# A change to a kernel

A Trainium2 kernel in Tile for eight cores. Each change is traced through the code before it is run; then its result is given, and at the end why.

## The inputs

From the reference program:

~~~python
kernel_name = 'mk_vit_tower_d2_tok_img1024_r4_e45bf7'
~~~

The reference program's inputs, by name, type and shape, before any split over the cores:

~~~text
x: bfloat16 [32, 3, 96, 96]
L0_tok_W_lin: bfloat16 [256, 768]
L0_tok_b_lin: bfloat16 [256]
L0_tok_class_token: bfloat16 [1, 1, 256]
L0_tok_position_embeddings: bfloat16 [1, 37, 256]
L0_attn_wq: bfloat16 [16, 64, 256]
L0_attn_wk: bfloat16 [16, 64, 256]
L0_attn_wv: bfloat16 [16, 64, 256]
L0_attn_wo: bfloat16 [256, 1024]
L0_ffn_w1: bfloat16 [256, 1024]
L0_ffn_b1: bfloat16 [1024]
L0_ffn_w2: bfloat16 [1024, 256]
L0_ffn_b2: bfloat16 [256]
L1_attn_Wq: bfloat16 [256, 1024]
L1_attn_Wk: bfloat16 [256, 1024]
L1_attn_Wv: bfloat16 [256, 1024]
L1_attn_Wo: bfloat16 [1024, 256]
L1_attn_bo: bfloat16 [256]
L1_ffn_gate_weight: bfloat16 [8, 256]
L1_ffn_w1: bfloat16 [8, 1024, 256]
L1_ffn_b1: bfloat16 [8, 1024]
L1_ffn_w2: bfloat16 [8, 256, 1024]
L1_ffn_b2: bfloat16 [8, 256]
~~~

## The kernel

This version passes the check below. Parts that the changes do not touch are left out, as marked.

~~~python
import numpy as np
import ml_dtypes
import concourse.bass as bass
from concourse import mybir
BF = mybir.dt.bfloat16
F16 = mybir.dt.float16
F32 = mybir.dt.float32
ALU = mybir.AluOpType
ACTF = mybir.ActivationFunctionType
AX = mybir.AxisListType
RG = [list(range(8))]
CORES = ("core_a", "core_b", "hbm")
NT = 148
S = 37
NEG = -8.0e9
KSEL = 9472 - 6144 + 1
NIT = 5
MAGIC = 49152.0
MAGIC4 = 3145728.0
GRPF = ((0, 2), (2, 3), (5, 3))
BACT = (0,)
FILL = (6, 8, 2, 2, 2, 6, 8, 6, 3, 2, 3)
GRP3 = ((0, 3), (3, 3), (6, 2))
def input_shard_spec():
    return {
        "x": (CORES, None, None, None),
        "L0_attn_wq": (CORES, None, None),
        "L0_attn_wk": (CORES, None, None),
        "L0_attn_wv": (CORES, None, None),
        "L0_attn_wo": (None, CORES),
        "L1_ffn_w1": (CORES, None, None),
        "L1_ffn_w2": (CORES, None, None),
    }
def _bf(a):
    return np.ascontiguousarray(a).astype(ml_dtypes.bfloat16)
def _consts():
    ident = np.eye(128, dtype=np.float32)
# ... lines 38 to 41 left out
    masks = np.zeros((128, 37), np.float32)
    par2 = np.zeros((128, 2), np.float32)
    for b in (0, 64):
        for q in range(37):
            masks[b + q, q + 1:] = NEG
            par2[b + q, b // 64] = 1.0
    tsel = np.zeros((8, 8, NT), np.float32)
    for j in range(8):
        tsel[j, j, :] = 1.0
    f32c = np.zeros((128, 16 + NIT), np.float32)
    for p in range(128):
        f32c[p, p // 8] = 1.0
    for i in range(NIT):
        f32c[:, 16 + i] = (np.arange(128) // 8 + 1) * 2.0 / 17.0 ** (i + 1)
    return dict(
        c0=_bf(np.concatenate([ident, np.pad(selpos, ((0, 89), (0, 0))), masks, par2], axis=1)),
        tsel=_bf(tsel.reshape(8, -1)), f32c=f32c)
def kernel(tc, ins, outs):
    nc = tc.nc
    ET = mybir.EngineType
    with tc.manual_schedule(engines={ET.PE, ET.DVE, ET.Activation}):
        _body(tc, nc, ins, outs)
def _body(tc, nc, ins, outs):
    out = outs[0]
    K = _consts()
    dr = {n: nc.inline_tensor(a, name="kc_" + n) for n, a in K.items()}
    with tc.sbuf_pool(name="sb", bufs=1) as sb:
        def T(shape, dt, name):
            return sb.tile(shape, dt, name=name)
        cmA = tc.sbuf_pool(name="sbA", bufs=1)
        sbA = cmA.__enter__()
        def TA(shape, dt, name):
            return sbA.tile(shape, dt, name=name)
        warm = T([1, 4], F32, "warm")
# ... lines 76 to 82 left out
        V_ = nc.vector
        A_ = nc.scalar
# ... lines 85 to 87 left out
        A_.dma_start(out=c0[:], in_=dr["c0"][:, :])
        nc.sync.dma_start(out=xr[:], in_=ins["x"].rearrange("b c (hp p) w -> (b c hp) (p w)", p=16))
        A_.dma_start(out=wsn[:, 1, :], in_=ins["L0_attn_wk"].rearrange("h e d -> (h e) d"))
# ... lines 91 to 97 left out
        ident = c0[:, 0:128]
        selpos = c0[:, 128:202]
        masks = c0[:, 202:239]
        par2 = c0[:, 239:241]
        e1n = TA([128, 8, 256], BF, "e1n")
        e2n = T([128, 2, 1024], BF, "e2n")
        fw1 = T([128, 2, 1024], BF, "fw1")
        fw2 = T([128, 8, 256], BF, "fw2")
        XT = TA([128, 6, NT], BF, "XT")
# ... lines 107 to 111 left out
        onesh = T([128, 128], F16, "onesh")
        nc.gpsimd.memset(onesh[:], 1.0)
        bm4 = T([128, 3], F32, "bm4")
# ... lines 115 to 120 left out
        QT = T([128, 8, 176], BF, "QT")
        KT = T([128, 8, 176], BF, "KT")
# ... lines 123 to 125 left out
        PT = [T([128, 8, 2, 64], BF, f"PT{i}") for i in range(2)]
# ... lines 127 to 129 left out
        tsel = T([128, 8, NT], BF, "tsel")
        nc.gpsimd.memset(tsel[:], 0.0)
        fb1 = T([128, 128], BF, "fb1")
        nc.gpsimd.memset(fb1[:], 0.0)
        eb1 = T([128, 8, 128], BF, "eb1")
        nc.gpsimd.memset(eb1[:], 0.0)
        rows = T([1, 2, 256], BF, "rows")
        gw = T([8, 256], BF, "gw")
        eb2 = T([8, 256], BF, "eb2")
        fcst = T([128, 16 + NIT], F32, "fcst")
        grp = fcst[:, 0:16]
        w1l = [T([128, 2, 1024], BF, "L1" + n) for n in ("Wq", "Wk", "Wv")]
        wo1 = T([128, 8, 256], BF, "L1Wo")
        def later_loads():
            L = nc.sync.dma_start
            for t in (e1n[0:1, 0, 0:1], e2n[0:1, 0, 0:1], fw1[0:1, 0, 0:1], fw2[0:1, 0, 0:1]):
                V_.memset(t, 0.0)
            L(out=e1n[:], in_=ins["L1_ffn_w1"][0].rearrange("(t p) d -> p t d", p=128))
            L(out=fw1[:], in_=ins["L0_ffn_w1"].rearrange("(t p) d -> p t d", p=128))
            L(out=e2n[:], in_=ins["L1_ffn_w2"][0].rearrange("(t p) d -> p t d", p=128))
            L(out=tsel[0:8].rearrange("p a b -> p (a b)"), in_=dr["tsel"][:, :])
            L(out=fb1[0:8, :], in_=ins["L0_ffn_b1"].rearrange("(t p) -> t p", p=128))
            L(out=rows[:, 0, :], in_=ins["L0_ffn_b2"][:].unsqueeze(0))
            L(out=fw2[:], in_=ins["L0_ffn_w2"].rearrange("(t p) d -> p t d", p=128))
            L(out=gw[:], in_=ins["L1_ffn_gate_weight"][:, :])
            for n, t in zip(("Wq", "Wk", "Wv"), w1l):
                L(out=t[:], in_=ins["L1_attn_" + n].rearrange("(t p) d -> p t d", p=128))
            L(out=wo1[:], in_=ins["L1_attn_Wo"].rearrange("(t p) d -> p t d", p=128))
            L(out=rows[:, 1, :], in_=ins["L1_attn_bo"][:].unsqueeze(0))
            L(out=eb1[0:8, :, :], in_=ins["L1_ffn_b1"].rearrange("e (t p) -> t e p", p=128))
            L(out=fcst[:], in_=dr["f32c"][:, :])
            L(out=eb2[:], in_=ins["L1_ffn_b2"][:, :])
        wlT = T([128, 6, 256], BF, "wlT")
        wsT = T([128, 1024], BF, "wsT")
# ... lines 164 to 168 left out
        E2 = T([128, 8, 2048], BF, "E2")
# ... lines 170 to 175 left out
        V = [T([128, 16, 65], BF, f"V{t}") for t in range(2)]
# ... lines 177 to 183 left out
        OT = [[T([128, 4, 74], BF, f"OT{t}{i}") for i in range(2)] for t in range(2)]
        Lraw = T([8, NT], F32, "Lraw")
        Ln = T([128, NT], F32, "Ln")
        Lall = T([128, 8, NT], F32, "Lall")
# ... lines 188 to 196 left out
        invB = T([128, 1], F32, "invB")
        def cp(eng, o, i):
            if eng is A_:
                A_.copy(o, i)
            else:
                eng.tensor_copy(o, i)
        with tc.psum_pool(name="pd", bufs=1) as pd:
          scr = pd.tile([128, 512], F32, name="scr")
          def fill(n, w=512):
              for _ in range(n):
                  nc.tensor.matmul(scr[:, 0:w], lhsT=wide[:, 0:128], rhs=wide[:, 0:w], start=True, stop=True, skip_group_check=True)
          with tc.psum_pool(name="pp", bufs=7) as pp:
            def PS(name="ps"):
                return pp.tile([128, 512], F32, tag="ps", name=name)
            def PSB(name="psb"):
                return pp.tile([128, 1024], BF, tag="ps", name=name)
# ... lines 213 to 253 left out
            for t in range(2):
                o = h0[t][0:74, 0:256]
                for ft in range(6):
                    nc.tensor.matmul(o, lhsT=XT[:, ft, 74 * t:74 * t + 74], rhs=wlT[:, ft, :], start=False, stop=(ft == 5))
            def ln_stats(t, src):
                V_.bn_stats(st[t][:], src)
                V_.bn_aggr(mv[t][:], st[t][:])
                V_.tensor_scalar(ve[t][:], mv[t][:, 1:2], 1e-5, None, op0=ALU.add)
                nc.gpsimd.tensor_tensor(rstd[t][:], ve[t][:], mhalf[0:74, :], op=ALU.pow)
            def ln_finish(srcs, pad=False):
                p = PSB()
                for t in range(2):
                    V_.tensor_scalar(xn[t][:], srcs[t], mv[t][:, 0:1], rstd[t][:], op0=ALU.subtract, op1=ALU.mult)
                    for k in range(2):
                        nc.tensor.transpose(p[:, k * NT + t * 74:k * NT + t * 74 + 74], xn[t][:, k * 128:(k + 1) * 128], ident[0:74, 0:74])
                V_.tensor_copy(xnT[:, :, :], p[:, 0:2 * NT].rearrange("p (k n) -> p k n", k=2))
                if pad:
                    A_.copy(xnP[:, :, :, 0:37], p[:, 0:2 * NT].rearrange("p (k i s) -> p k i s", k=2, i=4))
            def attention(l, wq, wk, wv, wo, bo, mid):
                for g, (t0, n) in enumerate(GRP3):
                    for wt, dst, eng in ((wq, QT, A_), (wk, KT, V_)):
                        p = PS()
                        for j in range(n):
                            for k in range(2):
                                nc.tensor.matmul(p[:, j * NT:(j + 1) * NT], lhsT=wt(k, t0 + j), rhs=xnT[:, k, :], start=(k == 0), stop=(k == 1))
                        cp(eng, dst[:, t0:t0 + n, 0:NT], p[:, 0:n * NT].rearrange("p (a b) -> p a b", a=n))
                def vproj(pair, n, eng):
                    p = PS("pv")
                    for k in range(2):
                        nc.tensor.matmul(p[:, :], lhsT=xnP[:, k, 2 * pair:2 * pair + 2, :].rearrange("p a b -> p (a b)"), rhs=wv(k, n), start=(k == 0), stop=(k == 1))
                    cp(eng, V[pair][:, n * 8:n * 8 + 8, 0:64], p[:, :].rearrange("p (h e) -> p h e", h=8))
                def scores(pair):
                    ps = []
                    for ip in range(2):
                        img = pair * 2 + ip
                        p = PS("psc")
                        pv3 = p[:, 0:296].rearrange("p (a b) -> p a b", a=8)
                        if l == 0:
                            nc.tensor.matmul(pv3, lhsT=ident, rhs=masks.unsqueeze(1).to_broadcast([128, 8, 37]), start=True, stop=False, skip_group_check=True)
                        for par in range(2):
                            b = par * 64
                            for hp in range(8):
                                nc.tensor.matmul(p[b:b + 64, hp * 37:hp * 37 + 37], lhsT=QT[b:b + 64, hp, img * 37:img * 37 + 64],
                                                 rhs=KT[b:b + 64, hp, img * 37:img * 37 + 37], start=(l == 1 and hp == 0), stop=False, skip_group_check=True)
                        V_.tensor_reduce(negm[:, img, :], pv3, axis=AX.X, op=ALU.max, negate=True)
                        ps.append(pv3)
                    return ps
                def soft(pair, ps):
                    for ip in range(2):
                        nc.tensor.matmul(ps[ip], lhsT=ident, rhs=negm[:, pair * 2 + ip, :].unsqueeze(2).to_broadcast([128, 8, 37]), start=False, stop=True, skip_group_check=True)
                        A_.activation(Pm[pair][:, :, ip, 0:37], ps[ip], ACTF.Exp, scale=0.125)
                def ptr(pair, eng):
                    p = PSB("ppt")
                    for hp in range(8):
                        nc.tensor.transpose(p[:, hp * 128:hp * 128 + 128], Pm[pair][:, hp, :, :].rearrange("p a b -> p (a b)"), ident)
                    cp(eng, PT[pair][:, :, :, 0:37], p[:, :].rearrange("p (h i q) -> p h i q", h=8, i=2)[:, :, :, 0:37])
                def pv(pair):
                    work = []
                    for h0_, n in ((0, 4), (4, 6), (10, 6)):
                        pso = PS("pso")
                        pv3 = pso[:, 0:n * 65].rearrange("p (h e) -> p h e", h=n)
                        for ip in range(2):
                            b = ip * 64
                            for j in range(n):
                                hd = h0_ + j
                                nc.tensor.matmul(pso[b:b + 64, j * 65:j * 65 + 65], lhsT=PT[pair][b:b + 37, hd // 2, hd % 2, :], rhs=V[pair][b:b + 37, hd, :],
                                                 start=True, stop=True, skip_group_check=True)
                        if h0_ == 0:
                            A_.copy(Og[pair][:], pv3)
                            pv3 = Og[pair][:]
                        work.append((h0_, n, pv3))
                    o3 = On[pair][:].rearrange("p a b c -> p (a b) c")
                    def rec(i):
                        h0_, n, pv3 = work[i]
                        V_.reciprocal(rsum[i][:, pair, 0:n], pv3[:, :, 64])
                    def mul(i, eng):
                        h0_, n, pv3 = work[i]
                        eng.tensor_tensor((Op[pair][:] if i == 0 else o3[:, h0_:h0_ + n, :]), pv3[:, :, 0:64], rsum[i][:, pair, 0:n].unsqueeze(2).to_broadcast([128, n, 64]), op=ALU.mult)
                    rec(1)
                    rec(0)
                    mul(0, nc.gpsimd)
                    mul(1, V_)
                    rec(2)
                    mul(2, V_)
                def otr(pair):
                    for i, eng in ((1, V_), (0, A_)):
                        pT = PSB("pT")
                        for j in range(4):
                            hp = i * 4 + j
                            src = Op[pair][:, 2 * hp:2 * hp + 2, :].rearrange("p a b -> p (a b)") if hp < 2 else On[pair][:, hp, :, :].rearrange("p a b -> p (a b)")
                            nc.tensor.transpose(pT[:, j * 128:j * 128 + 128], src, ident)
                        cp(eng, OT[pair][i][:].rearrange("p h (i s) -> p h i s", i=2), pT[:, 0:512].rearrange("p (h i s) -> p h i s", h=4, i=2)[:, :, :, 0:37])
                def proj(t):
                    p = PS("po")
                    o = p[0:74, 0:256]
                    if bo is not None:
                        nc.tensor.matmul(o, lhsT=ones[0:1, 0:74], rhs=bo, start=True, stop=False)
                    for j, hp in enumerate((4, 5, 6, 7, 0, 1, 2, 3)):
                        nc.tensor.matmul(o, lhsT=OT[t][hp // 4][:, hp % 4, :], rhs=wo(hp), start=(j == 0 and bo is None), stop=(j == 7))
                    V_.tensor_tensor(h[t][:], h[t][:], o, op=ALU.add)
                    ln_stats(t, h[t][:])
                vproj(0, 0, A_)
                fill(FILL[8])
                p0 = scores(0)
                p1 = scores(1)
                vproj(0, 1, A_)
                vproj(1, 0, V_)
                soft(0, p0)
                vproj(1, 1, V_)
                soft(1, p1)
                fill(FILL[2])
                ptr(0, V_)
                fill(FILL[3])
                pv(0)
                ptr(1, A_)
                m0 = mid(0)
                pv(1)
                m1 = mid(1)
                otr(0)
                proj(0)
                otr(1)
                fill(FILL[4])
                proj(1)
                for m in (m0, m1):
                    if m:
                        m()
                A_.activation(warm[:, 2:3], OT[1][0][0:1, 0, 0:1], ACTF.Gelu if l == 0 else ACTF.Gelu_apprx_tanh)
            for t in range(2):
                ln_stats(t, h0[t][0:74, 0:256])
            fill(FILL[1])
            ln_finish([h0[0][0:74, 0:256], h0[1][0:74, 0:256]], True)
            for t in range(2):
                A_.copy(h[t][:], h0[t][0:74, 0:256])
            def tre1(k):
                p = PSB()
                for t in range(8):
                    nc.tensor.transpose(p[:, t * 128:t * 128 + 128], e1n[:, t, k * 128:(k + 1) * 128], ident)
                return lambda: A_.copy(e1T[:, k, :], p[:, :])
            def tre2(i):
                p = PSB()
                for j in range(4):
                    for dt in range(2):
                        nc.tensor.transpose(p[:, j * 256 + dt * 128:j * 256 + dt * 128 + 128], e2n[:, dt, (i * 4 + j) * 128:(i * 4 + j + 1) * 128], ident)
                A_.copy(e2T[:, i * 4:i * 4 + 4, :].rearrange("p a b -> p (a b)"), p[:, :])
# ... lines 398 to 405 left out
            cmA.__exit__(None, None, None)
            cmF = tc.sbuf_pool(name="sbF", bufs=1, reuse_waits="tile")
            sbF = cmF.__enter__()
            yb = sbF.tile([128, 8, NT], BF, name="yb")
            GR = []
            for g, (t0, n) in enumerate(GRPF):
# ... lines 412 to 417 left out
                W = n * NT
                GR.append((t0, n, p, W) + tuple(sbF.tile([128, W], F32, name=f"{nm}{g}") for nm in ("xq", "w", "u", "g0", "g1")))
# ... lines 420 to 422 left out
            def f1(g):
                t0, n, p, W, xq, w, u, g0, g1 = GR[g]
                if g == 1:
                    A_.activation(xq[:], p[:, 0:W], ACTF.Identity, bias=bm4[:, 2:3])
                else:
                    V_.tensor_scalar(xq[:], p[:, 0:W], MAGIC, None, op0=ALU.add)
                V_.tensor_scalar(w[:], xq[:], MAGIC + 0.125, MAGIC4, op0=ALU.subtract, op1=ALU.add)
            def f2(g):
                t0, n, p, W, xq, w, u, g0, g1 = GR[g]
                A_.activation(g0[:], w[:], ACTF.Gelu, bias=bm4[:, 0:1])
                A_.activation(g1[:], w[:], ACTF.Gelu, bias=bm4[:, 1:2])
            def fu(g):
                t0, n, p, W, xq, w, u, g0, g1 = GR[g]
                if g < 2:
                    V_.scalar_tensor_tensor(u[:], w[:], MAGIC4 - MAGIC, xq[:], op0=ALU.subtract, op1=ALU.subtract)
                else:
                    nc.gpsimd.tensor_scalar(u[:], w[:], MAGIC4 - MAGIC, None, op0=ALU.subtract)
                    nc.gpsimd.tensor_tensor(u[:], u[:], xq[:], op=ALU.subtract)
            def f3(g):
                t0, n, p, W, xq, w, u, g0, g1 = GR[g]
                yv = yb[:, t0:t0 + n, :].rearrange("p a b -> p (a b)")
                return [lambda: (V_ if g < 2 else nc.gpsimd).tensor_tensor(xq[:], g1[:], g0[:], op=ALU.subtract),
                        lambda: V_.scalar_tensor_tensor(w[:], u[:], -4.0, xq[:], op0=ALU.mult, op1=ALU.mult),
                        lambda: V_.tensor_tensor(xq[:], w[:], g0[:], op=ALU.add),
                        lambda: V_.tensor_scalar(yv, xq[:], MAGIC, MAGIC, op0=ALU.add, op1=ALU.subtract)]
            def mmf2(g):
                t0, n = GR[g][:2]
                for t in range(2):
                    for j in range(t0, t0 + n):
                        nc.tensor.matmul(pf[t][0:74, 0:256], lhsT=yb[:, j, t * 74:t * 74 + 74], rhs=fw2[:, j, :], start=False, stop=(j == 7))
            f1(0)
            fu(0)
            f1(1)
            f2(0)
            f1(2)
            f2(1)
            fu(2)
            a, b, c = f3(0), f3(1), f3(2)
            a[0]()
            fu(1)
            f2(2)
            c[0]()
            tre2(0)
            tre2(1)
            with tc.collective(replica_groups=RG, shared_outs=[E2[:]], sems=1, stream="w") as cc:
                (r1,) = cc.sems
                cc.remote_dma_broadcast_einops(E2[:], e2T[:].rearrange("p a b -> p (a b)"), remote_sem=r1, repeat="R p f -> S p R f")
                cc.wait_inc(r1, 16, acquire=[E2[:]])
            fill(FILL[6])
            for f in (a[1], b[0], a[2], b[1], a[3]):
                f()
            mmf2(0)
            fill(FILL[9])
            for f in (b[2], c[1], b[3]):
                f()
            mmf2(1)
            fill(FILL[10])
            A_.activation(warm[:, 3:4], GR[2][8][0:1, 0:1], ACTF.Exp)
            c[2]()
            c[3]()
            mmf2(2)
            fo = [sbF.tile([74, 256], F32, name=f"fo{t}") for t in range(2)]
            for t in range(2):
                A_.activation(fo[t][:], pf[t][0:74, 0:256], ACTF.Identity, bias=bm4[0:74, 2:3])
                V_.scalar_tensor_tensor(h[t][:], fo[t][:], MAGIC, h[t][:], op0=ALU.subtract, op1=ALU.add)
                ln_stats(t, h[t][:])
            cmF.__exit__(None, None, None)
            p = PSB()
            for k in range(2):
                nc.tensor.transpose(p[:, k * 8:k * 8 + 8], gw[:, k * 128:(k + 1) * 128], ident[0:8, 0:8])
            A_.copy(gws[:], p[:, 0:16].rearrange("p (k e) -> p k e", k=2))
            A_.activation(gsq[:], gw[:], ACTF.Square, accum_out=gss[:])
            A_.activation(gsh[:], gss[:], ACTF.Copy, scale=1.01)
            p = PS()
            nc.tensor.matmul(p[0:1, 0:8], lhsT=gsh[:], rhs=ident[0:8, 0:8], start=True, stop=True)
            V_.tensor_reduce(gmx[:], p[0:1, 0:8], axis=AX.X, op=ALU.max)
            nc.tensor.matmul(p[:, 16:17], lhsT=ones[0:1, :], rhs=gmx[:], start=True, stop=True, skip_group_check=True)
            A_.activation(bnd[:], p[:, 16:17], ACTF.Copy, scale=272.0, bias=1e-30)
            p = PSB()
            for t in range(8):
                nc.tensor.transpose(p[:, t * 8:t * 8 + 8], eb1n[:, t * 128:(t + 1) * 128], ident[0:8, 0:8])
            A_.copy(eb1T[:], p[:, 0:64])
            fill(FILL[7])
            ln_finish([h[0][:], h[1][:]], True)
            for k in range(2):
                nc.gpsimd.tensor_copy(gwT[:, k, :, :], gws[:, k, :].unsqueeze(1).to_broadcast([128, 16, 8]))
            nc.gpsimd.tensor_tensor(invB[:], bnd[:], mhalf[:, 0:1], op=ALU.pow)
            attention(1, lambda k, t: w1l[0][:, k, t * 128:(t + 1) * 128], lambda k, t: w1l[1][:, k, t * 128:(t + 1) * 128],
                      lambda k, n: w1l[2][:, k, n * 512:(n + 1) * 512], lambda hp: wo1[:, hp, :], rows[0:1, 1, :], lambda i: None)
            fill(FILL[7])
            ln_finish([h[0][:], h[1][:]])
            p = PS()
            for k in range(2):
                nc.tensor.matmul(p[:, 0:NT], lhsT=gwT[:, k, :, :].rearrange("p a b -> p (a b)"), rhs=xnT[:, k, :], start=(k == 0), stop=(k == 1))
            V_.tensor_scalar(Ln[:], p[:, 0:NT], invB[:], None, op0=ALU.mult)
            A_.copy(Lraw[:], p[0:8, 0:NT])
        with tc.collective(replica_groups=RG, shared_outs=[Lall[:]], sems=1, stream="l") as cc:
            (r1,) = cc.sems
            cc.remote_dma_broadcast_einops(Lall[:], Ln[:], remote_sem=r1, repeat="R p f -> S p R f")
            cc.wait_inc(r1, 16, acquire=[Lall[:]])
        cmB = tc.sbuf_pool(name="sbB", bufs=1, reuse_waits="tile")
        sbB = cmB.__enter__()
        def TB(shape, dt, name):
            return sbB.tile(shape, dt, name=name)
        hT = [TB([128, 8, NT], BF, f"hT{e}") for e in range(8)]
        junk = TB([128, 8 * NT], BF, "junk")
        j16 = TB([128, 16], F32, "j16")
        cnt = TB([128, 1], F32, "cnt")
        sc = TB([128, 16], F16, "sc")
        nst = TB([128, 1], F32, "nst")
        lo = TB([128, 1], F32, "lo")
        tb = TB([128, 1], F32, "tb")
        thr = TB([128, 1], F32, "thr")
        gT = TB([8, NT], BF, "gT")
        Gbc = TB([128, 8, NT], BF, "Gbc")
        z = [TB([128, 2, NT], BF, f"z{e}") for e in range(4)]
        zg = [TB([128, NT], BF, f"zg{e}") for e in range(2)]
        res = TB([74, 2, 256], BF, "res")
        fin = [TB([74, 8, 256], BF, f"fin{t}") for t in range(2)]
        with tc.psum_pool(name="pm", bufs=1, reuse_waits="tile") as pm, tc.psum_pool(name="pg", bufs=2, reuse_waits="tile") as pg, tc.psum_pool(name="pm2", bufs=5, reuse_waits="tile") as pm2:
            fo2 = pm.tile([128, 512], F32, name="fo2")
            pc = pg.tile([128, 512], F32, tag="g", name="pc")
            def mm1(e, grp3):
                t0, n = grp3
                p = pm2.tile([128, 512], F32, tag="h", name="ph")
                pv = p[:, 0:n * NT].rearrange("p (a b) -> p a b", a=n)
                pe = t0 not in BACT
                if pe:
                    nc.tensor.matmul(pv, lhsT=eb1[:, e, :], rhs=tsel[:, t0:t0 + n, :], start=True, stop=False, skip_group_check=True)
                for j in range(n):
                    for k in range(2):
                        nc.tensor.matmul(p[:, j * NT:(j + 1) * NT], lhsT=E1[:, e, k * 1024 + (t0 + j) * 128:k * 1024 + (t0 + j + 1) * 128], rhs=xnT[:, k, :], start=(not pe and k == 0), stop=(k == 1), skip_group_check=True)
                if pe:
                    A_.activation(hT[e][:, t0:t0 + n, :], pv, ACTF.Gelu_apprx_tanh)
                else:
                    for j in range(n):
                        A_.activation(hT[e][:, t0 + j, :], p[:, j * NT:(j + 1) * NT], ACTF.Gelu_apprx_tanh, bias=eb1T[:, (t0 + j) * 8 + e:(t0 + j) * 8 + e + 1])
            ys = {}
            def mm2(e):
                y = pm2.tile([128, 512], F32, tag="h", name="y")
                ys[e] = y
                for dt in range(2):
                    for t in range(8):
                        nc.tensor.matmul(y[:, dt * NT:(dt + 1) * NT], lhsT=E2[:, e, t * 256 + dt * 128:t * 256 + dt * 128 + 128], rhs=hT[e][:, t, :], start=(t == 0), stop=(t == 7))
            def gated(e):
                for dt in range(2):
                    for t in range(8):
                        nc.tensor.matmul(yg[dt][:, 0:NT], lhsT=E2[:, e, t * 256 + dt * 128:t * 256 + dt * 128 + 128], rhs=hT[e][:, t, :], start=(e == 4 and t == 0), stop=(e == 7 and t == 7))
            todo = [(mm1, e, g) for e in range(8) for g in GRP3] + [(mm2, e) for e in range(4)]
            def run(k):
                for _ in range(min(k, len(todo))):
                    f, *a = todo.pop(0)
                    f(*a)
            RUN = (9, 5, 5, 5, 2)
            run(RUN[0])
            V_.memset(lo[:], -1.0)
            V_.tensor_scalar(thr[:], fcst[:, 16:17], 1.0, None, op0=ALU.subtract)
            for i in range(NIT):
                step = 2.0 / 17.0 ** (i + 1)
                V_.tensor_scalar(junk[:], Lall[:].rearrange("p a b -> p (a b)"), thr[:], None, op0=ALU.is_ge, op1=ALU.add, accum_out=cnt[:])
                V_.tensor_scalar(sc[:], grp, cnt[:], None, op0=ALU.mult)
                if i:
                    run(RUN[i])
                nc.tensor.matmul(pc[:, i * 16:i * 16 + 16], lhsT=onesh[:, :], rhs=sc[:], start=True, stop=True)
                if i + 1 < NIT:
                    V_.tensor_tensor(tb[:], lo[:], fcst[:, 17 + i:18 + i], op=ALU.add)
                V_.tensor_scalar(j16[:], pc[:, i * 16:i * 16 + 16], KSEL - 0.5, None, op0=ALU.is_ge, op1=ALU.add, accum_out=nst[:])
                if i + 1 < NIT:
                    V_.scalar_tensor_tensor(thr[:], nst[:], step, tb[:], op0=ALU.mult, op1=ALU.add)
                V_.scalar_tensor_tensor(lo[:], nst[:], step, lo[:], op0=ALU.mult, op1=ALU.add)
            run(1)
            V_.tensor_scalar(lo[:], lo[:], 1.0 / 17.0 ** (NIT + 1), None, op0=ALU.subtract)
            V_.scalar_tensor_tensor(gT[:], Ln[0:8, :], lo[0:8, :], Lraw[:], op0=ALU.is_ge, op1=ALU.mult)
            for i, (e0, n) in enumerate(((4, 3), (0, 2), (7, 1), (2, 2))):
                p = pg.tile([128, 512], F32, tag="g", name="pgt")
                for j in range(n):
                    nc.tensor.matmul(p[:, j * NT:(j + 1) * NT], lhsT=tsel[0:8, e0 + j, 0:128], rhs=gT[:], start=True, stop=True)
                cp(V_ if i == 0 else A_, Gbc[:, e0:e0 + n, :], p[:, 0:n * NT].rearrange("p (a b) -> p a b", a=n))
                if i == 1:
                    run(99)
                    for t in range(2):
                        nc.tensor.matmul(fo2[0:74, t * 256:(t + 1) * 256], lhsT=gT[:, t * 74:(t + 1) * 74], rhs=eb2[:, :], start=(t == 0), stop=False, skip_group_check=True)
            def gate(e):
                V_.tensor_tensor(z[e][:], ys[e][:, 0:2 * NT].rearrange("p (a b) -> p a b", a=2), Gbc[:, e, :].unsqueeze(1).to_broadcast([128, 2, NT]), op=ALU.mult)
            def gateh(e):
                V_.tensor_tensor(hT[e][:], hT[e][:], Gbc[:, e, :].unsqueeze(1).to_broadcast([128, 8, NT]), op=ALU.mult)
            def acc(zt, last=False):
                for t in range(2):
                    for dt in range(2):
                        nc.tensor.matmul(fo2[0:74, t * 256 + dt * 128:t * 256 + dt * 128 + 128], lhsT=zt[dt][:, t * 74:t * 74 + 74], rhs=ident, start=False, stop=last, skip_group_check=True)
            yg = [pm2.tile([128, 512], F32, tag="h", name=f"yg{dt}") for dt in range(2)]
            for e in range(4):
                gateh(e + 4)
                gate(e)
            for e in range(4):
                gated(e + 4)
                acc([z[e][:, dt, :] for dt in range(2)])
            V_.tensor_copy(zg[0][:], yg[0][:, 0:NT])
            A_.copy(zg[1][:], yg[1][:, 0:NT])
            acc([zg[dt][:] for dt in range(2)], True)
            for t in range(2):
                V_.tensor_tensor(res[:, t, :], h[t][:], fo2[0:74, t * 256:(t + 1) * 256], op=ALU.add)
        with tc.collective(replica_groups=RG, shared_outs=[fin[t][:] for t in range(2)], sems=2, stream="l") as cc:
            for t in range(2):
                cc.remote_dma_broadcast_einops(fin[t][:], res[:, t, :], remote_sem=cc.sems[t], repeat="R p f -> S p R f")
# ... lines 628 to 634 left out
~~~

## The check

Each version is built for the chip and then run in the instruction-level simulator with its race detector on. The run must end, and the outputs must be finite and agree with the reference within bounds. A version can fail by a data race, a semaphore race, a deadlock, NaN or inf, wrong values, a read of memory that it has not written, or a refusal by the build. The simulator fills memory that was never written with NaN and refuses most reads of bytes that still belong to an earlier tile. Tile gives a tile its slot at its first write; tiles of one tag take their slots in the order in which the code first writes them, while other ready work may be reordered; a deadlock over slots is found when the kernel is built.

## Change 1, to the kernel above

~~~diff
--- before.py
+++ after.py
@@ -18,8 +18,8 @@
 MAGIC = 49152.0
 MAGIC4 = 3145728.0
 GRPF = ((0, 2), (2, 3), (5, 3))
-BACT = (0,)
-FILL = (6, 8, 2, 2, 2, 6, 8, 6, 3, 2, 3)
+BACT = ((0, 3, 6),) * 6 + ((0, 6),) * 2
+FILL = (6, 8, 0, 2, 2, 6, 8, 8, 0, 2, 3)
 GRP3 = ((0, 3), (3, 3), (6, 2))
 def input_shard_spec():
     return {
@@ -48,14 +48,23 @@
     tsel = np.zeros((8, 8, NT), np.float32)
     for j in range(8):
         tsel[j, j, :] = 1.0
-    f32c = np.zeros((128, 16 + NIT), np.float32)
+    offs = np.arange(128)[:, None] // 8 + 1
+    tab = np.zeros((128, NIT + 1, 17), np.float32)
+    for i in range(NIT):
+        tab[:, i, 0:16] = 2.0 / 17.0 ** (i + 1)
+    off = [offs[:, 0] * 2.0 / 17.0 ** (i + 1) for i in range(NIT)]
+    tab[:, 0, 16] = -1.0 + off[1]
+    tab[:, NIT, 0] = -1.0 + off[0]
+    for i in range(1, NIT):
+        nxt = off[i + 1] if i + 1 < NIT else np.full(128, -2e-7)
+        tab[:, NIT, i] = nxt - off[i]
+    g17 = np.zeros((128, 2, 17), np.float16)
     for p in range(128):
-        f32c[p, p // 8] = 1.0
-    for i in range(NIT):
-        f32c[:, 16 + i] = (np.arange(128) // 8 + 1) * 2.0 / 17.0 ** (i + 1)
+        g17[p, 0, p // 8] = 1.0
+    g17[:, 1, 16] = 64.0
     return dict(
         c0=_bf(np.concatenate([ident, np.pad(selpos, ((0, 89), (0, 0))), masks, par2], axis=1)),
-        tsel=_bf(tsel.reshape(8, -1)), f32c=f32c)
+        tsel=_bf(tsel.reshape(8, -1)), f32c=tab.reshape(128, -1), g17=g17.reshape(128, -1))
 def kernel(tc, ins, outs):
     nc = tc.nc
     ET = mybir.EngineType
@@ -136,8 +145,8 @@
         rows = T([1, 2, 256], BF, "rows")
         gw = T([8, 256], BF, "gw")
         eb2 = T([8, 256], BF, "eb2")
-        fcst = T([128, 16 + NIT], F32, "fcst")
-        grp = fcst[:, 0:16]
+        fcst = T([128, NIT + 1, 17], F32, "fcst")
+        g17 = T([128, 2, 17], F16, "g17")
         w1l = [T([128, 2, 1024], BF, "L1" + n) for n in ("Wq", "Wk", "Wv")]
         wo1 = T([128, 8, 256], BF, "L1Wo")
         def later_loads():
@@ -157,7 +166,8 @@
             L(out=wo1[:], in_=ins["L1_attn_Wo"].rearrange("(t p) d -> p t d", p=128))
             L(out=rows[:, 1, :], in_=ins["L1_attn_bo"][:].unsqueeze(0))
             L(out=eb1[0:8, :, :], in_=ins["L1_ffn_b1"].rearrange("e (t p) -> t e p", p=128))
-            L(out=fcst[:], in_=dr["f32c"][:, :])
+            L(out=fcst[:].rearrange("p a b -> p (a b)"), in_=dr["f32c"][:, :])
+            L(out=g17[:].rearrange("p a b -> p (a b)"), in_=dr["g17"][:, :])
             L(out=eb2[:], in_=ins["L1_ffn_b2"][:, :])
         wlT = T([128, 6, 256], BF, "wlT")
         wsT = T([128, 1024], BF, "wsT")
@@ -282,14 +292,17 @@
                     for k in range(2):
                         nc.tensor.matmul(p[:, :], lhsT=xnP[:, k, 2 * pair:2 * pair + 2, :].rearrange("p a b -> p (a b)"), rhs=wv(k, n), start=(k == 0), stop=(k == 1))
                     cp(eng, V[pair][:, n * 8:n * 8 + 8, 0:64], p[:, :].rearrange("p (h e) -> p h e", h=8))
-                def scores(pair):
+                def sbank(img):
+                    p = PS("psc")
+                    if l == 0:
+                        nc.tensor.matmul(p[:, 0:296].rearrange("p (a b) -> p a b", a=8), lhsT=ident, rhs=masks.unsqueeze(1).to_broadcast([128, 8, 37]), start=True, stop=False, skip_group_check=True)
+                    return p
+                def scores(pair, banks):
                     ps = []
                     for ip in range(2):
                         img = pair * 2 + ip
-                        p = PS("psc")
+                        p = banks[img]
                         pv3 = p[:, 0:296].rearrange("p (a b) -> p a b", a=8)
-                        if l == 0:
-                            nc.tensor.matmul(pv3, lhsT=ident, rhs=masks.unsqueeze(1).to_broadcast([128, 8, 37]), start=True, stop=False, skip_group_check=True)
                         for par in range(2):
                             b = par * 64
                             for hp in range(8):
@@ -343,37 +356,40 @@
                             src = Op[pair][:, 2 * hp:2 * hp + 2, :].rearrange("p a b -> p (a b)") if hp < 2 else On[pair][:, hp, :, :].rearrange("p a b -> p (a b)")
                             nc.tensor.transpose(pT[:, j * 128:j * 128 + 128], src, ident)
                         cp(eng, OT[pair][i][:].rearrange("p h (i s) -> p h i s", i=2), pT[:, 0:512].rearrange("p (h i s) -> p h i s", h=4, i=2)[:, :, :, 0:37])
-                def proj(t):
-                    p = PS("po")
-                    o = p[0:74, 0:256]
-                    if bo is not None:
+                po = []
+                def proj(t, half):
+                    if half == 0:
+                        po.append(PS("po"))
+                    o = po[t][0:74, 0:256]
+                    if bo is not None and half == 0:
                         nc.tensor.matmul(o, lhsT=ones[0:1, 0:74], rhs=bo, start=True, stop=False)
-                    for j, hp in enumerate((4, 5, 6, 7, 0, 1, 2, 3)):
-                        nc.tensor.matmul(o, lhsT=OT[t][hp // 4][:, hp % 4, :], rhs=wo(hp), start=(j == 0 and bo is None), stop=(j == 7))
-                    V_.tensor_tensor(h[t][:], h[t][:], o, op=ALU.add)
-                    ln_stats(t, h[t][:])
-                vproj(0, 0, A_)
-                fill(FILL[8])
-                p0 = scores(0)
-                p1 = scores(1)
-                vproj(0, 1, A_)
-                vproj(1, 0, V_)
+                    for hp in ((4, 5, 6, 7), (0, 1, 2, 3))[half]:
+                        nc.tensor.matmul(o, lhsT=OT[t][hp // 4][:, hp % 4, :], rhs=wo(hp), start=(hp == 4 and bo is None), stop=(hp == 3))
+                    if half:
+                        V_.tensor_tensor(h[t][:], h[t][:], o, op=ALU.add)
+                        ln_stats(t, h[t][:])
+                banks = [sbank(i) for i in range(4)]
+                p0 = scores(0, banks)
+                p1 = scores(1, banks)
                 soft(0, p0)
-                vproj(1, 1, V_)
+                vproj(0, 0, V_)
                 soft(1, p1)
-                fill(FILL[2])
+                vproj(0, 1, V_)
                 ptr(0, V_)
+                vproj(1, 0, A_)
+                ptr(1, A_)
+                vproj(1, 1, A_)
                 fill(FILL[3])
                 pv(0)
-                ptr(1, A_)
+                pv(1)
                 m0 = mid(0)
-                pv(1)
                 m1 = mid(1)
                 otr(0)
-                proj(0)
+                proj(0, 0)
                 otr(1)
-                fill(FILL[4])
-                proj(1)
+                proj(0, 1)
+                proj(1, 0)
+                proj(1, 1)
                 for m in (m0, m1):
                     if m:
                         m()
@@ -436,12 +452,11 @@
                 if g < 2:
                     V_.scalar_tensor_tensor(u[:], w[:], MAGIC4 - MAGIC, xq[:], op0=ALU.subtract, op1=ALU.subtract)
                 else:
-                    nc.gpsimd.tensor_scalar(u[:], w[:], MAGIC4 - MAGIC, None, op0=ALU.subtract)
-                    nc.gpsimd.tensor_tensor(u[:], u[:], xq[:], op=ALU.subtract)
+                    V_.scalar_tensor_tensor(u[:], w[:], MAGIC4 - MAGIC, xq[:], op0=ALU.subtract, op1=ALU.subtract)
             def f3(g):
                 t0, n, p, W, xq, w, u, g0, g1 = GR[g]
                 yv = yb[:, t0:t0 + n, :].rearrange("p a b -> p (a b)")
-                return [lambda: (V_ if g < 2 else nc.gpsimd).tensor_tensor(xq[:], g1[:], g0[:], op=ALU.subtract),
+                return [lambda: (nc.gpsimd if g else V_).tensor_tensor(xq[:], g1[:], g0[:], op=ALU.subtract),
                         lambda: V_.scalar_tensor_tensor(w[:], u[:], -4.0, xq[:], op0=ALU.mult, op1=ALU.mult),
                         lambda: V_.tensor_tensor(xq[:], w[:], g0[:], op=ALU.add),
                         lambda: V_.tensor_scalar(yv, xq[:], MAGIC, MAGIC, op0=ALU.add, op1=ALU.subtract)]
@@ -456,11 +471,12 @@
             f2(0)
             f1(2)
             f2(1)
+            a, b, c = f3(0), f3(1), f3(2)
+            fu(1)
+            a[0]()
+            b[0]()
+            f2(2)
             fu(2)
-            a, b, c = f3(0), f3(1), f3(2)
-            a[0]()
-            fu(1)
-            f2(2)
             c[0]()
             tre2(0)
             tre2(1)
@@ -469,24 +485,9 @@
                 cc.remote_dma_broadcast_einops(E2[:], e2T[:].rearrange("p a b -> p (a b)"), remote_sem=r1, repeat="R p f -> S p R f")
                 cc.wait_inc(r1, 16, acquire=[E2[:]])
             fill(FILL[6])
-            for f in (a[1], b[0], a[2], b[1], a[3]):
+            for f in (a[1], a[2], a[3], b[1]):
                 f()
             mmf2(0)
-            fill(FILL[9])
-            for f in (b[2], c[1], b[3]):
-                f()
-            mmf2(1)
-            fill(FILL[10])
-            A_.activation(warm[:, 3:4], GR[2][8][0:1, 0:1], ACTF.Exp)
-            c[2]()
-            c[3]()
-            mmf2(2)
-            fo = [sbF.tile([74, 256], F32, name=f"fo{t}") for t in range(2)]
-            for t in range(2):
-                A_.activation(fo[t][:], pf[t][0:74, 0:256], ACTF.Identity, bias=bm4[0:74, 2:3])
-                V_.scalar_tensor_tensor(h[t][:], fo[t][:], MAGIC, h[t][:], op0=ALU.subtract, op1=ALU.add)
-                ln_stats(t, h[t][:])
-            cmF.__exit__(None, None, None)
             p = PSB()
             for k in range(2):
                 nc.tensor.transpose(p[:, k * 8:k * 8 + 8], gw[:, k * 128:(k + 1) * 128], ident[0:8, 0:8])
@@ -502,11 +503,26 @@
             for t in range(8):
                 nc.tensor.transpose(p[:, t * 8:t * 8 + 8], eb1n[:, t * 128:(t + 1) * 128], ident[0:8, 0:8])
             A_.copy(eb1T[:], p[:, 0:64])
-            fill(FILL[7])
-            ln_finish([h[0][:], h[1][:]], True)
             for k in range(2):
                 nc.gpsimd.tensor_copy(gwT[:, k, :, :], gws[:, k, :].unsqueeze(1).to_broadcast([128, 16, 8]))
             nc.gpsimd.tensor_tensor(invB[:], bnd[:], mhalf[:, 0:1], op=ALU.pow)
+            fill(FILL[9])
+            for f in (b[2], c[1], b[3]):
+                f()
+            mmf2(1)
+            fill(FILL[10])
+            A_.activation(warm[:, 3:4], GR[2][8][0:1, 0:1], ACTF.Exp)
+            c[2]()
+            c[3]()
+            mmf2(2)
+            fo = [sbF.tile([74, 256], F32, name=f"fo{t}") for t in range(2)]
+            for t in range(2):
+                A_.activation(fo[t][:], pf[t][0:74, 0:256], ACTF.Identity, bias=bm4[0:74, 2:3])
+                V_.scalar_tensor_tensor(h[t][:], fo[t][:], MAGIC, h[t][:], op0=ALU.subtract, op1=ALU.add)
+                ln_stats(t, h[t][:])
+            cmF.__exit__(None, None, None)
+            fill(FILL[7])
+            ln_finish([h[0][:], h[1][:]], True)
             attention(1, lambda k, t: w1l[0][:, k, t * 128:(t + 1) * 128], lambda k, t: w1l[1][:, k, t * 128:(t + 1) * 128],
                       lambda k, n: w1l[2][:, k, n * 512:(n + 1) * 512], lambda hp: wo1[:, hp, :], rows[0:1, 1, :], lambda i: None)
             fill(FILL[7])
@@ -525,28 +541,25 @@
         def TB(shape, dt, name):
             return sbB.tile(shape, dt, name=name)
         hT = [TB([128, 8, NT], BF, f"hT{e}") for e in range(8)]
-        junk = TB([128, 8 * NT], BF, "junk")
-        j16 = TB([128, 16], F32, "j16")
-        cnt = TB([128, 1], F32, "cnt")
-        sc = TB([128, 16], F16, "sc")
-        nst = TB([128, 1], F32, "nst")
-        lo = TB([128, 1], F32, "lo")
-        tb = TB([128, 1], F32, "tb")
-        thr = TB([128, 1], F32, "thr")
+        junk = e2n[:].rearrange("p a b -> p (a b)")[:, 0:8 * NT]
+        j17 = TB([128, 17], F32, "j17")
+        cnt = [TB([128, 1], F16, f"cnt{i}") for i in range(NIT)]
+        thr = [TB([128, 1], F32, f"thr{i}") for i in range(NIT + 1)]
         gT = TB([8, NT], BF, "gT")
         Gbc = TB([128, 8, NT], BF, "Gbc")
         z = [TB([128, 2, NT], BF, f"z{e}") for e in range(4)]
         zg = [TB([128, NT], BF, f"zg{e}") for e in range(2)]
         res = TB([74, 2, 256], BF, "res")
         fin = [TB([74, 8, 256], BF, f"fin{t}") for t in range(2)]
-        with tc.psum_pool(name="pm", bufs=1, reuse_waits="tile") as pm, tc.psum_pool(name="pg", bufs=2, reuse_waits="tile") as pg, tc.psum_pool(name="pm2", bufs=5, reuse_waits="tile") as pm2:
-            fo2 = pm.tile([128, 512], F32, name="fo2")
-            pc = pg.tile([128, 512], F32, tag="g", name="pc")
+        with tc.psum_pool(name="pm", bufs=1, reuse_waits="tile") as pm, tc.psum_pool(name="py", bufs=4, reuse_waits="tile") as py, tc.psum_pool(name="pm2", bufs=3, reuse_waits="tile") as pm2:
+            pc = pm.tile([128, 512], F32, tag="c", name="pc")
+            for i in range(NIT):
+                nc.tensor.matmul(pc[:, i * 17:i * 17 + 17], lhsT=onesh[:, :], rhs=g17[:, 1, :], start=(i == 0), stop=False, skip_group_check=True)
             def mm1(e, grp3):
                 t0, n = grp3
                 p = pm2.tile([128, 512], F32, tag="h", name="ph")
                 pv = p[:, 0:n * NT].rearrange("p (a b) -> p a b", a=n)
-                pe = t0 not in BACT
+                pe = t0 not in BACT[e]
                 if pe:
                     nc.tensor.matmul(pv, lhsT=eb1[:, e, :], rhs=tsel[:, t0:t0 + n, :], start=True, stop=False, skip_group_check=True)
                 for j in range(n):
@@ -558,50 +571,49 @@
                     for j in range(n):
                         A_.activation(hT[e][:, t0 + j, :], p[:, j * NT:(j + 1) * NT], ACTF.Gelu_apprx_tanh, bias=eb1T[:, (t0 + j) * 8 + e:(t0 + j) * 8 + e + 1])
             ys = {}
-            def mm2(e):
-                y = pm2.tile([128, 512], F32, tag="h", name="y")
-                ys[e] = y
-                for dt in range(2):
-                    for t in range(8):
-                        nc.tensor.matmul(y[:, dt * NT:(dt + 1) * NT], lhsT=E2[:, e, t * 256 + dt * 128:t * 256 + dt * 128 + 128], rhs=hT[e][:, t, :], start=(t == 0), stop=(t == 7))
+            def mm2(e, dt):
+                if dt == 0:
+                    ys[e] = py.tile([128, 512], F32, tag="y", name="y")
+                y = ys[e]
+                for t in range(8):
+                    nc.tensor.matmul(y[:, dt * NT:(dt + 1) * NT], lhsT=E2[:, e, t * 256 + dt * 128:t * 256 + dt * 128 + 128], rhs=hT[e][:, t, :], start=(t == 0), stop=(t == 7))
             def gated(e):
                 for dt in range(2):
                     for t in range(8):
                         nc.tensor.matmul(yg[dt][:, 0:NT], lhsT=E2[:, e, t * 256 + dt * 128:t * 256 + dt * 128 + 128], rhs=hT[e][:, t, :], start=(e == 4 and t == 0), stop=(e == 7 and t == 7))
-            todo = [(mm1, e, g) for e in range(8) for g in GRP3] + [(mm2, e) for e in range(4)]
-            def run(k):
-                for _ in range(min(k, len(todo))):
-                    f, *a = todo.pop(0)
+            todo = []
+            for o in ("e0", "e1", "y0", "e2", "y1", "e3", "y2", "e4", "y3", "e5"):
+                k = int(o[1])
+                if o[0] == "e":
+                    todo += [(456 if g[1] == 3 else 304, mm1, (k, g)) for g in GRP3]
+                else:
+                    todo += [(608, mm2, (k, dt)) for dt in range(2)]
+            clock = [150]
+            def run_to(t):
+                while todo and clock[0] < t:
+                    d, f, a = todo.pop(0)
                     f(*a)
-            RUN = (9, 5, 5, 5, 2)
-            run(RUN[0])
-            V_.memset(lo[:], -1.0)
-            V_.tensor_scalar(thr[:], fcst[:, 16:17], 1.0, None, op0=ALU.subtract)
+                    clock[0] += d
+            V_.tensor_scalar(thr[0][:], fcst[:, NIT, 0:1], 0.0, None, op0=ALU.add)
             for i in range(NIT):
-                step = 2.0 / 17.0 ** (i + 1)
-                V_.tensor_scalar(junk[:], Lall[:].rearrange("p a b -> p (a b)"), thr[:], None, op0=ALU.is_ge, op1=ALU.add, accum_out=cnt[:])
-                V_.tensor_scalar(sc[:], grp, cnt[:], None, op0=ALU.mult)
+                V_.tensor_scalar(junk, Lall[:].rearrange("p a b -> p (a b)"), thr[i][:], None, op0=ALU.is_ge, op1=ALU.add, accum_out=cnt[i][:])
+                run_to(4750 + 1950 * i)
+                nc.tensor.matmul(pc[:, i * 17:i * 17 + 17], lhsT=cnt[i][:].to_broadcast([128, 128]), rhs=g17[:, 0, :], start=False, stop=True, skip_group_check=True)
                 if i:
-                    run(RUN[i])
-                nc.tensor.matmul(pc[:, i * 16:i * 16 + 16], lhsT=onesh[:, :], rhs=sc[:], start=True, stop=True)
-                if i + 1 < NIT:
-                    V_.tensor_tensor(tb[:], lo[:], fcst[:, 17 + i:18 + i], op=ALU.add)
-                V_.tensor_scalar(j16[:], pc[:, i * 16:i * 16 + 16], KSEL - 0.5, None, op0=ALU.is_ge, op1=ALU.add, accum_out=nst[:])
-                if i + 1 < NIT:
-                    V_.scalar_tensor_tensor(thr[:], nst[:], step, tb[:], op0=ALU.mult, op1=ALU.add)
-                V_.scalar_tensor_tensor(lo[:], nst[:], step, lo[:], op0=ALU.mult, op1=ALU.add)
-            run(1)
-            V_.tensor_scalar(lo[:], lo[:], 1.0 / 17.0 ** (NIT + 1), None, op0=ALU.subtract)
-            V_.scalar_tensor_tensor(gT[:], Ln[0:8, :], lo[0:8, :], Lraw[:], op0=ALU.is_ge, op1=ALU.mult)
-            for i, (e0, n) in enumerate(((4, 3), (0, 2), (7, 1), (2, 2))):
-                p = pg.tile([128, 512], F32, tag="g", name="pgt")
-                for j in range(n):
+                    V_.tensor_tensor(fcst[:, i, 16:17], thr[i][:], fcst[:, NIT, i:i + 1], op=ALU.add)
+                V_.scalar_tensor_tensor(j17[:], pc[:, i * 17:i * 17 + 17], KSEL - 0.5, fcst[:, i, :], op0=ALU.is_ge, op1=ALU.mult, accum_out=thr[i + 1][:])
+            run_to(1e9)
+            V_.scalar_tensor_tensor(gT[:], Ln[0:8, :], thr[NIT][0:8, :], Lraw[:], op0=ALU.is_ge, op1=ALU.mult)
+            fo2 = pm.tile([128, 512], F32, tag="c", name="fo2")
+            for i, e0 in enumerate((4, 0, 6, 2)):
+                p = pm2.tile([128, 512], F32, tag="h", name="pgt")
+                for j in range(2):
                     nc.tensor.matmul(p[:, j * NT:(j + 1) * NT], lhsT=tsel[0:8, e0 + j, 0:128], rhs=gT[:], start=True, stop=True)
-                cp(V_ if i == 0 else A_, Gbc[:, e0:e0 + n, :], p[:, 0:n * NT].rearrange("p (a b) -> p a b", a=n))
-                if i == 1:
-                    run(99)
-                    for t in range(2):
-                        nc.tensor.matmul(fo2[0:74, t * 256:(t + 1) * 256], lhsT=gT[:, t * 74:(t + 1) * 74], rhs=eb2[:, :], start=(t == 0), stop=False, skip_group_check=True)
+                cp(V_ if i == 0 else A_, Gbc[:, e0:e0 + 2, :], p[:, 0:2 * NT].rearrange("p (a b) -> p a b", a=2))
+            for t in range(2):
+                nc.tensor.matmul(fo2[0:74, t * 256:(t + 1) * 256], lhsT=gT[:, t * 74:(t + 1) * 74], rhs=eb2[:, :], start=(t == 0), stop=False, skip_group_check=True)
+            for g in GRP3:
+                mm1(6, g)
             def gate(e):
                 V_.tensor_tensor(z[e][:], ys[e][:, 0:2 * NT].rearrange("p (a b) -> p a b", a=2), Gbc[:, e, :].unsqueeze(1).to_broadcast([128, 2, NT]), op=ALU.mult)
             def gateh(e):
@@ -610,13 +622,20 @@
                 for t in range(2):
                     for dt in range(2):
                         nc.tensor.matmul(fo2[0:74, t * 256 + dt * 128:t * 256 + dt * 128 + 128], lhsT=zt[dt][:, t * 74:t * 74 + 74], rhs=ident, start=False, stop=last, skip_group_check=True)
-            yg = [pm2.tile([128, 512], F32, tag="h", name=f"yg{dt}") for dt in range(2)]
             for e in range(4):
                 gateh(e + 4)
                 gate(e)
-            for e in range(4):
-                gated(e + 4)
-                acc([z[e][:, dt, :] for dt in range(2)])
+            yg = [py.tile([128, 512], F32, tag="y", name=f"yg{dt}") for dt in range(2)]
+            gated(4)
+            for g in GRP3:
+                mm1(7, g)
+            acc([z[0][:, dt, :] for dt in range(2)])
+            gated(5)
+            acc([z[1][:, dt, :] for dt in range(2)])
+            gated(6)
+            acc([z[2][:, dt, :] for dt in range(2)])
+            acc([z[3][:, dt, :] for dt in range(2)])
+            gated(7)
             V_.tensor_copy(zg[0][:], yg[0][:, 0:NT])
             A_.copy(zg[1][:], yg[1][:, 0:NT])
             acc([zg[dt][:] for dt in range(2)], True)
~~~

### Trace

1. Hunks in order.
 - `BACT` becomes a per-expert tuple of 8; `FILL` entries 2, 7 and 8 change.
 - `_consts`: `f32c` becomes a [128, 6, 17] table; a new fp16 `g17` [128, 2, 17] is added.
 - `fcst` and `g17` get tiles and loads in `later_loads`.
 - Attention: mask matmuls move to `sbank`; `proj` is split into halves; the `vproj`, `ptr`, `pv` order changes (tag `ps`, 7 slots).
 - FFN0: `fu(2)` moves to VectorE, `b[0]` to GpSimd and earlier; the gate-weight block moves ahead of `mmf2(1)`.
 - Search: `junk` becomes a view of `e2n`; `cnt` is five fp16 tiles; `thr` is six tiles; PSUM pools become pm 1, py 4, pm2 3.
 - `mm2` takes `dt`; `todo` covers experts 0 to 5; `run_to` replaces `run`.
 - Tail: `fo2` moves to tag `c`; `pgt` to tag `h`; `mm1(6)` goes after the gate broadcast; `mm1(7)` goes after `gated(4)`.

2. `BACT[e]` has eight entries, so e = 7 gives (0, 6). Group t0 = 3 of expert 7 takes the PE bias and the others take `eb1T`. With e = 0 all three groups use ACT bias, and `start=(not pe and k == 0)` opens each column range. Within one bank, the j = 1 start clears written-bits of j = 0, whose two matmuls are already finished; data stays. Closed.

3. Is the table right? `thr[0]` = `fcst[:, 5, 0]` = -1 + off[0]. Round 0: the sum over 16 columns of (count >= 3328.5) times 2/17, plus column 16 times (-1 + off[1]). Column 16 must pass the test: the seed gives 128 * 1.0 * 64 = 8192, above 3328.5. So `thr[1]` = lo1 + off[1]. For i = 2, column 16 receives `thr[2] + off[3] - off[2]`, and the result is lo3 + off[3]. Round 4 uses -2e-7 - off[4], ending just under lo5. The old final offset was 1/17^6, about 4.1e-8; the last step is 2/17^5, about 1.4e-6, so the new offset stays a small part of a step. Closed on values.

4. Seeds in one bank: `start=(i == 0)` clears the whole 2 KiB bank; i = 1 to 4 find clear bits and overwrite, as the Trainium skill's PSUM page describes for matmuls without `first_mm`. The later `start=False` count matmul adds 0 to column 16 and the group counts to columns 0 to 15, whose seeds are 0. With a stationary operand of `cnt` repeated over 128 columns, output row m, column n is the sum over partitions of group n, the same for every m. Columns used end at 85.

5. `cnt` in fp16: a count per partition is at most 8 * 148 = 1184, exact in fp16. Could the builder refuse an fp16 `accum_out`? The Trainium skill does not say, and lines 76 to 87, where a permission might stand, are partly left out. This remains an open risk, not a finding.

6. Operand rules: `V_.scalar_tensor_tensor(j17[:], pc[...], ..., fcst[:, i, :], ...)` has one PSUM input and one SBUF input, which is within the one-PSUM-input rule for VectorE. `junk` needs 1184 elements of the 2048 in `e2n`; the last readers of `e2n` are the `tre2` transposes, traced before.

7. PSUM slots: 1 + 4 + 3 = 8 banks. Tag `c`: `pc` is last read in round 4, and `fo2` is first written after `gT`. Tag `y`: `ys[0..3]` fill four slots; `yg` is first written in `gated(4)`, after `gate(0)` to `gate(3)` are traced, so readers precede the reuse. Tag `h`: each `ph` and `pgt` is evacuated by ACT or VectorE without needing a later PE result. No cycle shows.

8. Attention slots: four score banks leave three of seven for `vproj` and `ptr`. The `soft` reads free the banks, and `vproj` is evacuated at once. `pv(0)` and `pv(1)` use three each, drained on VectorE, ACT and GpSimd (the latter reads `Og`, in SBUF). The `mid` callers are partly left out; even if two banks stay held to the end, `po[0]`, `po[1]` and the `pT` banks fit in five. In layer 1 `sbank` writes nothing, and `scores` writes first with `start=(l == 1 and hp == 0)` on each half of the partitions. Each half is two quadrants, so the second start does not clear the first half.

9. FFN0: `b[0]` now reads `g1` and `g0` of group 1, written by `f2(1)` above it. It overwrites `xq[1]`, which `fu(1)` has read just before. `c[0]` overwrites `xq[2]` after `fu(2)`. `a[0]` overwrites `xq[0]` after `fu(0)`. The loop list `(a[1], a[2], a[3], b[1])` then `(b[2], c[1], b[3])` keeps each chain in order. GpSimd touches only SBUF tiles here. The moved gate-weight block reads `gw`, `eb1n` and `mhalf`, none made by the FFN.

10. Who writes `hT[e]` before each reader? `todo` runs `mm1` for "e0" to "e5", all popped by `run_to(1e9)`. Expert 6 is written by `for g in GRP3: mm1(6, g)`. Then comes the unchanged loop `gateh(e + 4)`, `gate(e)` for e = 0 to 3:
 - e = 0: `gateh(4)` reads `hT[4]`, written.
 - e = 2: `gateh(6)` reads `hT[6]`, written by the lines just above.
 - e = 3: `gateh(7)` does `V_.tensor_tensor(hT[7][:], hT[7][:], Gbc[...], op=ALU.mult)`.

 Where has `hT[7]` been written? `todo` stops at 5, and the only `mm1(7, g)` stands after `gated(4)`, after this loop. The old `todo` covered `range(8)` and ended with `run(99)` ahead of the loop; that producer is gone.

11. Consequence: the `gateh(7)` read precedes every write of `hT[7]`, and Tile orders by traced order, so `mm1(7)` becomes a later overwrite instead of a producer. The bytes lie in `sbB`, opened after `sbA` and `sbF` were closed: they are either another tile's leftovers or never written. Either way the read is of undefined memory, over all 128 x 1184 elements.

12. Would it otherwise be harmless? No: `mm1(7)` then overwrites `hT[7]` with ungated activations, and `gated(7)` sums expert 7 without its gate, which would be wrong values too. That is met later than the read itself.

13. Weighing: the read in `gateh(7)` is certain on every schedule, since VectorE's order is the written one and no earlier write exists. The fp16 accumulator of step 5 could only pre-empt it through a builder rule not seen. NaN on the way or ungated values are the follow-on forms of the same fault. The forecast is a refused or undefined read of `hT[7]` as the first failure.

Verdict before the run: it reads memory that it has not written, or goes out of bounds (chance of passing: 3 in 100).

### Result

The version read memory that it had not written, or went out of bounds.

~~~text
concourse.bass_interp.WorkerFailure: Worker process crashed during simulation: 1 (exit code 1), 2 (exit code 1), 3 (exit code 1), 4 (exit code 1), 5 (exit code 1), 6 (exit code 1), 7 (exit code 1), 8 (exit code 1)
Worker 1 raised RuntimeError: Attempt to read data for sbuf tensor hT7_1222 (id: 118) accessed memory that's potentially conflicting with
- g11_728 (line 435, id: 103)
- xq2_737 (line 435, id: 104)
~~~

## Trying a fix

Steps 10 and 11 found it: `hT7_1222` is expert 7's tile, read by `gateh(7)` before `mm1(7, g)` wrote it; `g11_728` and `xq2_737` are closed `sbF` tiles still owning those bytes. Gating must follow the late `mm1(7, g)`, whose deliberate placement after `gated(4)` stays.

~~~diff
--- before.py
+++ after.py
@@ -624,5 +624,6 @@
                         nc.tensor.matmul(fo2[0:74, t * 256 + dt * 128:t * 256 + dt * 128 + 128], lhsT=zt[dt][:, t * 74:t * 74 + 74], rhs=ident, start=False, stop=last, skip_group_check=True)
             for e in range(4):
-                gateh(e + 4)
+                if e < 3:
+                    gateh(e + 4)
                 gate(e)
             yg = [py.tile([128, 512], F32, tag="y", name=f"yg{dt}") for dt in range(2)]
@@ -630,4 +631,5 @@
             for g in GRP3:
                 mm1(7, g)
+            gateh(7)
             acc([z[0][:, dt, :] for dt in range(2)])
             gated(5)
~~~

All eight column blocks of `hT[7]` are now written before `gateh(7)` gates them, and `gated(7)` reads gated data. `gateh(7)` waits for ScalarE, which waits for TensorE after `gated(4)`; that needs only earlier VectorE work, so no cycle forms and no tile is added. What remains is a fault further on, hidden so far: the fp32 rounding of the new threshold, `fo2` in tag `c`, or the left-out last lines. Chance of passing: 88 in 100.

The patched version passed the check.

The run confirms that gating after `mm1(7, g)` cures the fault and that nothing it hid fails the check; the patched version was not run on a chip. The late `mm1(7, g)` stays, so no part of the change is given up. By the code, moving those calls before the gating loop would also put the writer first (not run), but lose that placement. The forecast's "needs only earlier VectorE work" is false: ScalarE also copies `Gbc` parts and empties tag `h` banks, all earlier.

## Why change 1 failed

The deciding rule is the check's refusal to read bytes that still belong to an earlier tile, stated with the check. Before the change, `todo` covered `range(8)` and `run(99)` emptied it ahead of the gating loop, so every `hT[e]` had its writer first.

A chip would be harmed too (not run): `mm1(7)` would overwrite the early product of stale bytes, and `gated(7)` would sum expert 7 without its gate. The code settles that.

The trace in hindsight. The forecast was right. Step 10 decided it by walking the loop to e = 3. Recounted, 8192 in step 3, 85 columns in step 4, 1184 elements in step 6 and eight banks in step 7 hold. Step 11 left open leftovers or unwritten memory; the message shows leftovers. Step 5 doubted an fp16 `accum_out`; the simulation began, so the build accepted it, and the patched version keeps it and passes. Step 8 rested partly on left-out `mid` callers, and the passing run shows no deadlock there. Step 12's ungated expert 7 is absent from the patched version.

To carry over. When a change moves the producer of one item out of a shared work list to a later place, run every loop that reads the items to its last index and find each item's writer ahead of it.
